# A change to a kernel

A Trainium2 kernel in raw Bass. Each change is traced through the code before it is run; then its result is given, and at the end why.

## The inputs

From the reference program:

~~~python
kernel_name = 'mk_early_fusion_d2_tok_img512_r4_6f2d3e'
~~~

The reference program's inputs, by name, type and shape:

~~~text
x: float32 [32, 1, 128, 128]
txt: float32 [32, 77, 128]
L0_tok_W1_w: float32 [128, 256]
L0_tok_W1_b: float32 [128]
L0_tok_W1_sw: float32 [128, 256]
L0_tok_W1_sb: float32 [128]
L0_tok_W2_w: float32 [128, 256]
L0_tok_W2_b: float32 [128]
L0_tok_W2_sw: float32 [128, 256]
L0_tok_W2_sb: float32 [128]
L0_tok_W3_w: float32 [128, 128]
L0_tok_W3_b: float32 [128]
L0_tok_eps_in1: float32 [256]
L0_tok_eps_out1: float32 [128]
L0_tok_eps_in2: float32 [256]
L0_tok_eps_out2: float32 [128]
L0_attn_w_qkv: float32 [384, 128]
L0_attn_w_proj: float32 [128, 128]
L0_attn_b_proj: float32 [128]
L0_ffn_gfc1_w: float32 [128, 128]
L0_ffn_gfc1_b: float32 [128]
L0_ffn_gfc2_w: float32 [8, 128]
L0_ffn_gfc2_b: float32 [8]
L0_ffn_W1: float32 [512, 128]
L0_ffn_b1: float32 [512]
L0_ffn_W2: float32 [128, 512]
L0_ffn_b2: float32 [128]
L0_ffn_ln_g: float32 [128]
L0_ffn_ln_b: float32 [128]
L0_ffn_tv_W1: float32 [8, 512, 128]
L0_ffn_tv_b1: float32 [8, 512]
L0_ffn_tv_W2: float32 [8, 128, 512]
L0_ffn_tv_b2: float32 [8, 128]
L0_ffn_tv_ln_g: float32 [8, 128]
L0_ffn_tv_ln_b: float32 [8, 128]
L1_attn_Wq: float32 [128, 128]
L1_attn_bq: float32 [128]
L1_attn_Wk: float32 [128, 128]
L1_attn_bk: float32 [128]
L1_attn_Wv: float32 [128, 128]
L1_attn_bv: float32 [128]
L1_attn_Wp: float32 [128, 128]
L1_attn_bp: float32 [128]
L1_ffn_gate_w: float32 [8, 128]
L1_ffn_biases: float32 [8]
L1_ffn_w1: float32 [8, 128, 256]
L1_ffn_w3: float32 [8, 128, 256]
L1_ffn_w2: float32 [8, 256, 128]
L1_ffn_sw1: float32 [128, 256]
L1_ffn_sw3: float32 [128, 256]
L1_ffn_sw2: float32 [256, 128]
~~~

## The kernel

This version passes the check below. Parts that the changes do not touch are left out, as marked.

~~~python
from contextlib import ExitStack
import concourse.bass as bass
from concourse import mybir
P = 128
B, NP_, NT, D = 32, 64, 77, 128
N = NP_ + NT
T = B * N
NTAIL = N - P
CH = 376
NCH = T // CH
SUB = 94
NSUB = CH // SUB
H, HD = 8, 16
HT = H * NTAIL
E = 8
HID = 256
M = 384
MS = M // P
SPLIT = [0, 9, 18, 26, 32]
# ... lines 20 to 25 left out
RW = D + 2
# ... lines 27 to 36 left out
F = 512
# ... lines 38 to 44 left out
AX = mybir.AxisListType.X
F32 = mybir.dt.float32
F32R = mybir.dt.float32r
CONST = {}
_at = 0
for _name, _n in (("ident", 128), ("centre", 128), ("average", 128), ("pos", NP_), ("jmask", 8),
                  ("hmask", H), ("even", 1), ("odd", 1), ("pair", 64), ("vmask", 128), ("tmask", HT), ("dsel", NTAIL), ("rep", 72),
                  ("rank", E), ("tri", 128), ("ones", 128), ("row1", XT), ("row2", XT), ("tailrow", NG), ("region", E),
                  ("steps", CAP // M), ("before", E * E), ("which", E), ("first_of", E), ("turn", RT), ("nobody", 2 * MS)):
    CONST[_name] = (_at, _n)
    _at += _n
NCONST = _at
VECS = ["W1_b", "W1_sb", "W2_b", "W2_sb", "eps_out1", "eps_out2", "W3_b", "b_proj", "gfc1_b",
        "ln_g", "ln_b", "bq", "bk", "bv", "bp", "b1n", "b2n", "eo1", "eo2", "lng", "lnb", "bpn",
        "eps", "tmp0", "tmp1", "bqe", "bqo"]
VEC = {n: i for i, n in enumerate(VECS)}
SLOT = {n: i for i, n in enumerate(["W3", "gfc1", "proj", "v0", "Wq", "Wk", "Wv", "Wp",
                                    "n1a", "n1b", "n2a", "n2b", "gfc2", "gate", "tvg", "tvs"])}
# ... lines 63 to 69 stand in the diff
         "aux_set", "table", "ranks", "counts", "r_mm", "r_x", "r_tmm", "r_tx", "ranks_in", "bn", "mv_ready", "ln_rows", "rs_ready"]
NORMS = ["ln1", "ln2", "lnf", "lna"]
def is_known(u):
    return isinstance(u, int)
def reuse(eng, sem, u, depth):
    if is_known(u):
        if u >= depth:
            eng.wait_ge(sem, u - depth + 1)
    else:
        eng.wait_ge(sem, u - depth + 1)
def reuse3(eng, sem, u):
    if not is_known(u) or u >= 2:
        eng.wait_ge(sem, u * 3 - 3)
# ... lines 83 to 95 left out
def moe_steps(eng, body):
    last = NSH + RT - 1
    def at(g):
# ... lines 99 to 102 left out
    for g in range(NSH + 4):
        body(g, g % 2, *at(g))
# ... lines 105 to 108 left out
    for g in range(NSH + 4 + 2 * loops, last + 3):
        body(g, g % 2, *at(g))
def group_of(u):
    return next(g for g in range(NG) if u < SPLIT[g + 1])
def runs(c):
    found = []
    for i in range(MS * c, MS * c + MS):
# ... lines 116 to 118 left out
        elif found and found[-1][2] is not None:
            at, n, u, _ = found[-1]
            found[-1] = (at, n + 1, u, g)
# ... lines 122 to 124 left out
def tail_rows(g):
    return NTAIL * (SPLIT[g + 1] - SPLIT[g])
# ... lines 127 to 133 left out
def early_fusion(nc, x, txt, tok, attn0, ffn, attn1, moe, const, out):
    xs = nc.dram_tensor("rows_by_expert", (WHERE * M, RW), F32, kind="Internal").ap()
    yt = nc.dram_tensor("rows_by_token", (1 + 2 * HOMES + 2 * M, D), F32, kind="Internal").ap()
    with ExitStack() as ctx:
# ... lines 138 to 145 left out
        def S(name):
            if name not in sems:
                sems[name] = ctx.enter_context(nc.semaphore(name))
            return sems[name]
# ... lines 150 to 152 left out
        bank = [ps[0][:, :], ps[1][:, :]] + [ps3a[:, i, :] for i in range(3)] + [ps3b[:, i, :] for i in range(3)]
        hT = sb("hT", [P, T])
        xn = sb("xn", [P, T])
# ... lines 156 to 158 left out
        pq = sb("pq", [P, 2, P])
# ... lines 160 to 169 left out
        def take(n):
            a = used[0]
            used[0] += n
            assert used[0] <= arena.shape[1], used[0]
            return arena[:, a:a + n]
        ident = C("ident")
        xp = take(2 * 2048).rearrange("p (t r w c) -> p t r w c", t=2, r=16, w=8)
        xq = take(2 * 2048).rearrange("p (t w n) -> p t w n", t=2, w=8)
        xT = take(2 * 2048).rearrange("p (k n) -> p k n", k=2)
        wN = take(len(SLOT) * P).rearrange("p (s c) -> p s c", s=len(SLOT))
        wqk = take(2 * P).rearrange("p (s c) -> p s c", s=2)
        txn = take(B * D).rearrange("p (b d) -> p b d", b=B)
        sw = take(2 * 256).rearrange("p (k n) -> p k n", k=2)
        wraw = take(2 * 256).rearrange("p (k n) -> p k n", k=2)
        ei = take(2 * 256).rearrange("p (k n) -> p k n", k=2)
        ea = take(2 * 256).rearrange("p (k n) -> p k n", k=2)
        mish = take(2 * 5 * 512).rearrange("p (a k n) -> p a k n", a=2, k=5)
# ... lines 187 to 196 stand in the diff
        w1m = take(B * FW).rearrange("p (b f) -> p b f", b=B)
        w2m = take(B * F).rearrange("p (b f) -> p b f", b=B)
        tvc = sb("tvc", [P, 2, 1024], scope=early)
        tvb = sb("tvb", [E + 1, F + D], scope=early)
        g9 = sb("g9", [E + 1, B + 1], scope=early)
        gblk = sb("gblk", [P, 8, B], scope=early)
        gcol = sb("gcol", [72, B], scope=early)
        ghm = sb("ghm", [P, B], scope=early)
        merging = ctx.enter_context(ExitStack())
        mg_high = sb("mg_high", [P, 4, 256], F32R, scope=merging)
        mg_low = sb("mg_low", [P, 4, 256], F32R, scope=merging)
        gb_high = sb("gb_high", [P, 8 * B], F32R, scope=merging)
# ... lines 209 to 220 left out
        htail = sb("htail", [P, B * NTAIL])
        otail = sb("otail", [P, B * NTAIL])
# ... lines 223 to 252 left out
        b_q = take(2 * 2 * N).rearrange("p (k e n) -> p k e n", k=2, e=2)
        b_k = take(2 * N).rearrange("p (k n) -> p k n", k=2)
        b_qm = take(2 * HT).rearrange("p (k n) -> p k n", k=2)
        b_xt = take(2 * HT).rearrange("p (k n) -> p k n", k=2)
        b_ek = take(2 * HT).rearrange("p (k n) -> p k n", k=2)
        b_tt = take(2 * HT).rearrange("p (k n) -> p k n", k=2)
        b_v = take(2 * 2 * P).rearrange("p (k e n) -> p k e n", k=2, e=2)
        b_vt = take(2 * P).rearrange("p (k n) -> p k n", k=2)
        b_nm = take(2 * 9).rearrange("p (k h) -> p k h", k=2)
        b_s = take(2 * N).rearrange("p (k n) -> p k n", k=2)
        b_e = take(2 * 9 * N).rearrange("p (k h n) -> p k h n", k=2, h=9)
        b_et = take(2 * H * N).rearrange("p (k h n) -> p k h n", k=2, h=H)
        b_ett = take(2 * N).rearrange("p (k n) -> p k n", k=2)
        b_o = take(2 * N).rearrange("p (k n) -> p k n", k=2)
        b_wt = take(P)
# ... lines 268 to 279 left out
        yrow = sb("yrow", [P, 2, MS, D], scope=routed)
# ... lines 281 to 283 left out
        ysum = sb("ysum", [P, 2, XT, D])
        GB_, UB_, YB, XB, RB = (0, 2), (1, 3), 4, 5, 6
        def expert(part, kind, e, k):
            at = (HI13, LO13)[part] + kind * HID + k * P if kind < 2 else (HI2, LO2)[part] + k * P
            return wparts[:, e, at:at + P]
        def kind_part(part, kind):
            at = (HI13, LO13)[part] + kind * HID if kind < 2 else (HI2, LO2)[part]
            return wparts[:, :, at:at + HID]
# ... lines 292 to 295 left out
        def sample(buf, b):
            return buf[:, bass.ds(b * N, N)]
# ... lines 298 to 327 left out
        def _(sp):
            first = CONST["tri"][0]
            sp.dma_start(cst[:, 0:first], const[:, 0:first]).then_inc(S("const_in"), 16)
            for k, n in enumerate(("1", "2")):
# ... lines 332 to 337 left out
            for k, n in enumerate(("1", "2")):
# ... lines 339 to 358 left out
            sp.dma_start(tvb[0:E, F:F + D], ffn["tv_b2"]).then_inc(S("tvb_in"), 16)
            sp.dma_start(tvb[E:E + 1, 0:F], ffn["b1"].unsqueeze(0)).then_inc(S("tvb_in"), 16)
            sp.dma_start(tvb[E:E + 1, F:F + D], ffn["b2"].unsqueeze(0)).then_inc(S("tvb_in"), 16)
# ... lines 362 to 365 left out
            for w, (tv, base) in enumerate((("tv_W1", "W1"), ("tv_W2", "W2"))):
                tvr = ffn[tv].rearrange("e (j g) c -> (e j) (g c)", j=8)
                bsr = ffn[base].rearrange("(j g) c -> j (g c)", j=8)
                def load(n, r):
                    for half in range(2):
                        if not (is_known(n) and n == 0):
                            sp.wait_ge(S("mg_low"), n * 8 + (4 * r + 2 * half - 6))
                        at, cols = (n * 2 + (r - 8 * w)) * 1024 + 512 * half, slice(512 * half, 512 * half + 512)
                        sp.dma_start(tvc[0:64, r, cols], tvr[:, bass.ds(at, 512)]).then_inc(S(f"tv_in{r}{half}"), 16)
                        sp.dma_start(tvc[64:72, r, cols], bsr[:, bass.ds(at, 512)]).then_inc(S(f"tv_in{r}{half}"), 16)
# ... lines 376 to 383 left out
            for i, (dst, src) in enumerate(((m_w1, "w1"), (m_w3, "w3"))):
# ... lines 385 to 393 left out
            for k in range(2):
                sp.dma_start(y[k], zeros[:, 0:D].unsqueeze(1).to_broadcast([P, XT, D])).then_inc(S("yt_clear"), 16)
# ... lines 396 to 439 left out
            for c, (i0, n, u0, g) in enumerate(PARTS):
                for k in range(2):
                    sp.dma_start(ysum[:, k, i0:i0 + n], y[k, :, i0:i0 + n]).then_inc(S(f"y_in{c}"), 16)
            for c, (i0, n, u0, g) in enumerate(PARTS):
                if g is not None:
                    sp.wait_ge(S("o_done"), c + 1)
                    for v in range(SPLIT[g], SPLIT[g + 1]):
                        a = NTAIL * (v - SPLIT[g])
                        sp.dma_start(out[v, P:N], ysum[a:a + NTAIL, 1, i0 + n - 1]).then_inc(S("tails_stored"), 16)
# ... lines 449 to 453 left out
        def row1(u):
            return by_sample(xn)[:, u, 0:RW]
        def ln_pe(pe, name):
            done = NCH * NORMS.index(name)
            ln_a = ln_early if name in ("ln1", "ln2") else ln_late
            src = xn if name == "lnf" else hT
            follows = name == "lna"
            def body(t, r):
                if live(t, 0, NCH):
                    if t >= 4 or follows:
                        pe.wait_ge(S("ln_out"), t + (done - 3))
                    if name == "ln2" and t == 0:
                        pe.wait_ge(S("a_u_ready"), B)
                        pe.wait_ge(S("a_h"), -(-CH // N))
                    if name == "ln2" and t == 1:
                        pe.wait_ge(S("a_e_ready"), B)
                        pe.wait_ge(S("a_t_ready"), B)
                        pe.wait_ge(S("a_h"), B)
# ... lines 472 to 482 left out
        def ln_act(act, name):
# ... lines 484 to 486 left out
            for t in range(NCH + 2):
# ... lines 488 to 492 left out
                if live(t, 2, NCH):
                    q = (t - 2) % 4
                    act.wait_ge(S("ln_var_read"), t + (done - 1))
                    act.activation(ln_a[:, q, :], ln_a[:, q, :], ACT.Exp, scale=-0.5).then_inc(S("ln_rs"), 1)
                if live(t, 1, NCH):
                    q = (t - 1) % 4
                    act.wait_ge(S("ln_var"), t + done)
                    act.activation(ln_a[:, q, :], bank[4 + q % 2][:, 0:CH], ACT.Ln, bias=V("eps")).then_inc(S("ln_var_read"), 1)
        def ln_dve(dve, name):
# ... lines 502 to 506 left out
            def body(t, r):
# ... lines 508 to 512 left out
                if name != "lnf":
                    dve.tensor_tensor(chunk(xn, t), bank[r][:, 0:CH], ln_a[:, r, :], ALU.mult).then_inc(S("ln_out"), 1)
                else:
                    dve.scalar_tensor_tensor(chunk(xn, t), bank[r][:, 0:CH], V("lng"), ln_a[:, r, :], ALU.mult, ALU.mult).then_inc(S("ln_out"), 1)
                    dve.wait_ge(S("ln_out"), t + (done + 1))
                    dve.scalar_tensor_tensor(chunk(hT, t), chunk(xn, t), V("lnb"), chunk(hT, t), ALU.add, ALU.add).then_inc(S("lnf_added"), 1)
            for t in range(NCH):
                body(t, t % 4)
        @block.gpsimd
        def _(pool):
            pool.memset(V("eps"), LN_EPS).then_inc(S("eps_set"), 1)
            pool.memset(g9[:, B:B + 1], 1.0).then_inc(S("g9_ones"), 1)
            for c in range(4):
                pool.wait_ge(S("tok_n"), c + 1)
                pool.tensor_tensor(mish[:, c % 2, 4, :], mish[:, c % 2, 0, :], mish[:, c % 2, 2, :], ALU.mult).then_inc(S("tok_p"), 1)
            meet(pool, "ln1")
# ... lines 529 to 538 stand in the diff
                    for s in range(4):
                        pool.wait_ge(S("mg_high"), n * 8 + (4 * r + s + 1))
                        pool.tensor_tensor(mg_low[:, s, :], tvc[:, r, s * 256:(s + 1) * 256],
                                           mg_high[:, s, :].bitcast(F32), ALU.subtract).then_inc(S("mg_low"), 1)
            pool.wait_ge(S("mg_act"), 32)
            pool.wait_ge(S("mg_dve"), 32)
            def stage_w(t, r):
                reuse(pool, S("f_y"), t, 2)
                pool.tensor_copy(wst[:, r, F:2 * F], w2m[:, bass.ds(t, 1), :].rearrange("p a f -> p (a f)")).then_inc(S("f_w2"), 1)
            run_steps(pool, B, 0, stage_w, 2)
            meet(pool, "lnf")
            ids = [h.num for h in first_life]
            pool.sem_clear(range(min(ids), max(ids) + 1))
# ... lines 552 to 561 left out
            pool.tensor_copy(xr2[:, :, D + 1], C("row2")).then_inc(S("rows_set"), 1)
            for g in range(NG):
                i = SPLIT[g + 1] + g
                pool.tensor_copy(x1_t[:, g, D + 1:RW], C("row1")[:, i:i + 1]).then_inc(S("rows_set"), 1)
# ... lines 566 to 571 left out
            pool.tensor_copy(htail[:, :].rearrange("p (u n) -> p u n", n=NTAIL), by_sample(hT)[:, :, P:N]).then_inc(S("htail_set"), 1)
            normed(pool, "lna", NCH)
            def repeat_tail(u):
                reuse(pool, S("b_tl_done"), u, 2)
                pool.tensor_copy(b_xt[:, u % 2, :].rearrange("p (h n) -> p h n", h=H),
                                 xn[:, u * N + P:(u + 1) * N].unsqueeze(1).to_broadcast([P, H, NTAIL])).then_inc(S("b_xt_set"), 1)
            def masked_tail(u):
                pool.wait_ge(S("b_qk_ready"), u + 1)
                reuse(pool, S("b_st_done"), u, 2)
                pool.tensor_tensor(b_qm[:, u % 2, :].rearrange("p (a e n) -> p a e n", a=4, e=2),
                                   b_q[:, u % 2, :, P:N].unsqueeze(1).to_broadcast([P, 4, 2, NTAIL]),
                                   C("hmask").rearrange("p (a e) -> p a e", a=4).unsqueeze(3).to_broadcast([P, 4, 2, NTAIL]), ALU.mult).then_inc(S("b_qm_ready"), 1)
            def tail_keys(u):
# ... lines 585 to 588 left out
                pool.tensor_tensor(b_tt[0:HT, r, :].rearrange("p (h n) -> p h n", h=H), b_e[0:HT, r, 8, P:N].unsqueeze(1).to_broadcast([HT, H, NTAIL]),
                                   C("tmask", HT).rearrange("p (h n) -> p h n", h=H), ALU.mult).then_inc(S("b_tk_ready"), 1)
            def keep_tail(u):
                pool.wait_ge(S("b_o_ready"), u + 1)
                pool.tensor_copy(otail[:, u * NTAIL:(u + 1) * NTAIL], b_o[:, u % 2, P:N]).then_inc(S("otail_set"), 1)
            def normed_rows(i, src, dst, rows):
                pool.tensor_scalar(dst[:, 0:D], src, m_mv[0:rows, i, 0:1], m_rs[0:rows, i:i + 1], ALU.subtract, ALU.mult).then_inc(S("x1_set"), 1)
            def copied_rows(g, i, src, rows):
                pool.wait_ge(S("x1_set"), i + 1)
                pool.tensor_copy(xr2[0:rows, i, 0:D], src[:, 0:D]).then_inc(S("x2_set"), 1)
            def rows_of(g, i):
                if i == SPLIT[g + 1] + g:
                    return x1_t[0:tail_rows(g), g, :], ht_t[0:tail_rows(g), g, 0:D], tail_rows(g)
                return row1(i - g), kept(i - g).rearrange("p a d -> p (a d)"), P
            def make_rows(g, i):
# ... lines 604 to 607 left out
                if i < SPLIT[g + 1] + g:
                    pool.tensor_copy(dst[:, D + 1:RW], C("row1")[:, i:i + 1])
                copied_rows(g, i, dst, rows)
            def scatter(g, i):
# ... lines 612 to 616 left out
                for k, buf in enumerate((src, xr2[0:rows, i])):
# ... lines 618 to 650 left out
            for c, (i0, n, u0, g) in enumerate(PARTS):
# ... lines 652 to 655 left out
        def _(pe):
            pe.wait_ge(S("const_in"), 16)
            pe.wait_ge(S("psum_zero"), 8)
            def turn(units):
                for u in units:
# ... lines 661 to 673 left out
                    for i, (src, rows) in enumerate(srcs):
                        mm = pe.transpose(bank[5 + u % 3][:, i * rows:(i + 1) * rows], src, ident[0:rows, 0:rows])
                    mm.then_inc(S("turned"), 1)
            def product(c, j):
                for k in range(2):
                    mm = pe.matmul(bank[2 * (c % 2) + j], W(("n1", "n2")[j] + "ab"[k]), xT[:, k, 512 * c:512 * c + 512], start=k == 0, stop=k == 1)
                return mm
# ... lines 681 to 706 left out
            turn(TEXT[0:4])
            project(1)
            value(3)
            turn(TEXT[4:8])
            project(2)
            pe.wait_ge(S("turned_out"), len(turns))
            pe.wait_ge(S("vec_in"), 16 * 10)
            pe.matmul(bank[5][:, 0:P], wqk[:, 0, :], wqk[:, 1, :], start=True, stop=True)
            pe.matmul(bank[5][:, P:2 * P], wN[:, SLOT["v0"], :], W("proj"), start=True, stop=True)
            pe.wait_ge(S("wp_scaled"), 1)
            pe.matmul(bank[5][:, 2 * P:2 * P + 1], W("Wp"), V("bv"), start=True, stop=True).then_inc(S("wprod"), 1)
            project(3)
# ... lines 719 to 724 stand in the diff
                    reuse(pe, S("a_u_ready"), t, 1)
                    pe.matmul(bank[0][:, 0:N], pq[:, 0, :], sample(xn, t), start=True, stop=True).then_inc(S("a_u_done"), 1)
# ... lines 727 to 737 stand in the diff
                    pe.wait_ge(S("a_u_ready"), t)
# ... lines 739 to 750 stand in the diff
                    reuse(pe, S("a_h"), t - 4, 2)
# ... lines 752 to 758 stand in the diff
                if t < 4:
                    normed(pe, "ln2", 9 + t)
                reuse(pe, S("gh_done"), t, 4)
                pe.matmul(bank[t % 4][:, 0:GB], W("gfc1"), chunk(xn, t, GB), start=True, stop=True).then_inc(S("gh_mm"), 1)
            pe.wait_ge(S("gh_sum"), B // 2)
            pe.matmul(bank[4][0:E, 0:B], W("gfc2")[:, 0:E], ghm[:, :], start=True, stop=True).then_inc(S("g_mm"), 1)
            pe.wait_ge(S("g9_ready"), 2)
            pe.matmul(bank[5][0:72, 0:B], C("rep", E + 1), g9[:, 0:B], start=True, stop=True).then_inc(S("grep_mm"), 1)
            pe.wait_ge(S("tvb_in"), 64)
            for k in range(5):
                mm = pe.matmul(bank[6][:, k * B:(k + 1) * B], tvb[:, k * P:(k + 1) * P], g9[:, 0:B], start=True, stop=True, skip_group_check=True)
            mm.then_inc(S("bm_mm"), 1)
            pe.wait_ge(S("gblk_ready"), 1)
            def merge(n, r):
                for s in range(4):
# ... lines 774 to 776 left out
                    for k in range(2):
                        dst, at = bank[4 * r + s][:, k * 256:(k + 1) * 256], slice(k * P, (k + 1) * P)
                        pe.matmul(dst, mg_high[:, s, at], gb_high[:, :], start=True, stop=False, skip_group_check=True)
                        pe.matmul(dst, mg_high[:, s, at], gb_low[:, :], start=False, stop=False, skip_group_check=True)
                        mm = pe.matmul(dst, mg_low[:, s, at], gb_high[:, :], start=False, stop=True, skip_group_check=True)
                    mm.then_inc(S("mg_mm"), 1)
# ... lines 783 to 790 left out
            def ffn_step(t, r):
                if live(t, 0, B):
# ... lines 793 to 795 left out
                    for k in range(4):
                        mm = pe.matmul(bank[2 * r + k // 2][:, (k % 2) * N:(k % 2) * N + N], wst[:, r, k * P:(k + 1) * P],
                                       sample(xn, t), start=True, stop=True, skip_group_check=True)
                    mm.then_inc(S("f_mm"), 1)
                if live(t, 1, B):
# ... lines 801 to 805 left out
                    for k in range(4):
                        mm = pe.matmul(bank[4 + q][:, 0:N], wst[:, q, F + k * P:F + (k + 1) * P], hbuf[:, q, k, :],
                                       start=k == 0, stop=k == 3)
                    mm.then_inc(S("f_y"), 1)
# ... lines 810 to 815 left out
            def kept_tails(g):
# ... lines 817 to 820 left out
                m, at = tail_rows(g), slice(NTAIL * SPLIT[g], NTAIL * SPLIT[g + 1])
                pe.matmul(bank[1][0:m, 0:P + E], htail[:, at], idg[:, :], start=True, stop=False, skip_group_check=True)
                pe.matmul(bank[1][0:m, 0:P + E], otail[:, at], wpg[:, :], start=False, stop=True, skip_group_check=True).then_inc(S("r_tmm"), 1)
            def ranks(g, b, at):
                pe.wait_ge(S("counts"), g + 1)
                pe.matmul(bank[b][:, at:at + E], C("tri"), m_e[0][:, :], start=True, stop=True, skip_group_check=True)
                pe.matmul(bank[b][:, at + E:at + 2 * E], C("ones"), m_e[0][:, :], start=False, stop=True, skip_group_check=True).then_inc(S("ranks"), 1)
            def attn1_step(t):
# ... lines 829 to 840 left out
                if live(t, 5, B):
                    u = t - 5
                    o = bank[1][:, KEPT_AT:KEPT_AT + P + E]
                    pe.matmul(o, hT[:, u * N:u * N + P], idg[:, :], start=fresh, stop=False, skip_group_check=True)
                    pe.matmul(o, b_o[:, u % 2, 0:P], wpg[:, :], start=False, stop=True, skip_group_check=True).then_inc(S("b_hm_done"), 1)
                    fresh = False
                if live(t, 4, B):
# ... lines 848 to 850 left out
                    for at, left in ((0, b_v[:, r]), (N, None)):
                        for e in range(2):
                            for i in range(4):
                                rows = slice(32 * i, 32 * i + 32)
                                pe.matmul(bank[1][rows, at:at + N], C("pair")[:, 32 * e:32 * e + 32] if left is None else left[:, e, rows], b_et[:, r, 2 * i + e, :],
                                          start=fresh and e == 0 and at == 0, stop=False, skip_group_check=True)
                    pe.matmul(bank[1][:, 0:N], b_vt[0:HT, r, :], b_ett[0:HT, r, :], start=False, stop=True, skip_group_check=True)
                    pe.matmul(bank[1][:, N:2 * N], C("vmask", HT), b_ett[0:HT, r, :], start=False, stop=True, skip_group_check=True).then_inc(S("b_a_done"), 1)
                if live(t, 0, B) or live(t, 3, B):
                    at_least(pe, S("b_et_dve"), min(t - 2, B))
                    if live(t, 0, B):
                        xs_ = sample(xn, t)
# ... lines 863 to 868 left out
                        pe.matmul(bank[0][:, 0:N], W("Wq"), xs_, start=True, stop=True, skip_group_check=True)
                        mm = pe.matmul(bank[0][:, N:2 * N], W("Wk"), xs_, start=True, stop=True, skip_group_check=True)
                    if live(t, 3, B):
                        u = t - 3
                        mm = pe.matmul(bank[0][:, 2 * N:2 * N + P], xn[:, u * N:u * N + P], W("Wv"), start=True, stop=True, skip_group_check=True)
                    mm.then_inc(S("b_qkv_done"), 1)
                if live(t, 1, B):
                    pe.wait_ge(S("b_qk_ready"), t)
                    for h in (0, 2, 1, 3, 4, 6, 5, 7):
# ... lines 878 to 881 left out
                        mm = pe.matmul(bank[2 + i][:, e * N:e * N + N], b_q[rows, q, e, 0:P], b_k[rows, q, :], start=True, stop=True, skip_group_check=True)
                        if h == 7:
                            pe.wait_ge(S("b_qm_ready"), t)
                            mm = pe.matmul(bank[5][0:HT, 2 * N:3 * N], b_qm[:, q, :], b_k[:, q, :], start=True, stop=True, skip_group_check=True)
                            mm.then_inc(S("b_st_done"), 1)
                        elif e == 1:
                            mm.then_inc(S("b_s_done"), 1)
                if live(t, 2, B):
# ... lines 890 to 893 left out
                    for h in range(H):
                        mm = pe.transpose(bank[6 + h // 4][:, (h % 4) * P:(h % 4) * P + P], b_e[:, r, h, 0:P], ident)
                    mm.then_inc(S("b_t_done"), 1)
# ... lines 897 to 901 left out
                    pe.transpose(bank[0][:, 0:HT], b_e[0:HT, r, 8, 0:P], ident[0:HT, 0:HT])
                    pe.transpose(bank[0][0:HT, HT:HT + P], b_ek[:, r, :], ident)
                    pe.matmul(bank[0][0:HT, HT + P:HT + N], b_tt[0:HT, r, :], C("dsel", HT), start=True, stop=True, skip_group_check=True)
                    pe.wait_ge(S("b_xt_set"), u + 1)
                    pe.matmul(bank[0][0:HT, HT + N:HT + N + P], b_xt[:, r, :], W("Wv"), start=True, stop=True, skip_group_check=True).then_inc(S("b_tl_done"), 1)
# ... lines 907 to 909 left out
            pe.transpose(bank[0][:, P:2 * P], W("Wp"), ident).then_inc(S("gate_mm"), 1)
            pe.wait_ge(S("idg_set"), 2)
            pe.wait_ge(S("wt_set"), 1)
            pe.matmul(bank[0][:, 0:E], b_wt, idg[:, P:P + E], start=True, stop=True, skip_group_check=True)
            pe.matmul(bank[0][:, P:2 * P + E], V("bpn").to_broadcast([P, P]), idg[:, :], start=True, stop=True, skip_group_check=True).then_inc(S("bias_mm"), 1)
# ... lines 915 to 949 left out
            def turn_in(g, q):
                at_least(pe, S("x_lo"), g)
                if is_known(g) and g < NSH:
                    pe.wait_ge(S("x1_set"), MS * g + MS)
                    for at, n, u, k in runs(g):
                        for s in range(n):
                            src = x1_t[:, k, 0:D] if u is None else row1(u + s)[:, 0:D]
                            mm = pe.transpose(bank[XB][:, (at + s) * P:(at + s + 1) * P], src, ident)
                else:
                    at_least(pe, S(f"xrow_in{q}"), 8 * (g - NSH - q) + 16)
                    for s in range(MS):
                        mm = pe.transpose(bank[XB][:, s * P:(s + 1) * P], xrow[:, q, s, 0:D], ident)
                mm.then_inc(S("x_tp"), 1)
            def turn_out(g, q):
                at_least(pe, S("y_taken"), g + 1)
                at_least(pe, S("yrow"), g)
                for s in range(MS):
                    mm = pe.transpose(bank[RB][:, s * P:(s + 1) * P], yT[:, q, s * P:(s + 1) * P], ident)
                mm.then_inc(S("y_tp"), 1)
# ... lines 969 to 988 left out
        def _(act):
# ... lines 990 to 1002 left out
            def turned(units):
                for u in units:
                    kind, srcs, dst, rows = turns[u]
                    act.wait_ge(S("turned"), u + 1)
                    act.copy(dst, bank[5 + u % 3][:, 0:len(srcs) * rows].rearrange("p (a b) -> p a b", a=len(srcs))).then_inc(S("turned_out"), 1)
            def gate_bias(c):
# ... lines 1009 to 1011 left out
                act.activation(mish[:, c % 2, 0, :], bank[2 * (c % 2)], ACT.Identity, bias=V("b1n")).then_inc(S("tok_gb"), 1)
            def gate_exp(c):
                act.wait_ge(S("tok_m"), c + 1)
                act.activation(mish[:, c % 2, 1, :], mish[:, c % 2, 1, :], ACT.Exp).then_inc(S("tok_e"), 1)
            turned(X0[0:5])
            act.wait_ge(S("n_b"), 2)
            gate_bias(0)
            turned(X0[5:6])
            gate_exp(0)
            gate_bias(1)
            turned(X1)
            gate_exp(1)
            gate_bias(2)
            gate_exp(2)
            gate_bias(3)
            turned(TEXT[0:4])
# ... lines 1028 to 1042 stand in the diff
                    act.copy(a_v[:, (r - 3) % 2].rearrange("p m n -> p (m n)"), bank[7][:, 0:2 * P]).then_inc(S("a_v_ready"), 1)
                if live(t, 1, B):
# ... lines 1045 to 1052 stand in the diff
            for t in range(B // 2):
                act.wait_ge(S("gh_mm"), t + 1)
                reuse(act, S("gh_sum"), t, 4)
                act.activation(gate_hidden(t).rearrange("p a n -> p (a n)"), bank[t % 4][:, 0:GB], ACT.Relu, bias=V("gfc1_b")).then_inc(S("gh_done"), 1)
            for w in range(2):
                with act.Fori(4 * w, 4 * w + 4) as n:
                    for r in range(2):
                        for s in (0, 2):
                            act.wait_ge(S("mg_mm"), n * 8 + (4 * r + s + 1))
                            act.copy(merged_dst(w, n * 2 + (r - 8 * w), s),
                                     bank[4 * r + s].rearrange("p (g j b) -> p g j b", g=2, j=8)).then_inc(S("mg_act"), 1)
            act.wait_ge(S("bm_copied"), 1)
            act.wait_ge(S("mg_act"), 32)
            act.wait_ge(S("mg_dve"), 32)
            def ffn_step(t, r):
                if live(t, 0, B):
                    reuse(act, S("f_mm"), t, 2)
                    act.copy(wst[:, r, 0:F], w1m[:, bass.ds(t, 1), 0:F].rearrange("p a f -> p (a f)")).then_inc(S("f_w1"), 1)
                if live(t, 1, B):
# ... lines 1072 to 1074 left out
                    act.activation(hbuf[:, q, 0, :], bank[2 * q][:, 0:N], ACT.Relu, bias=merged_bias(t - 1, 0))
                    act.activation(hbuf[:, q, 1, :], bank[2 * q][:, N:2 * N], ACT.Relu, bias=merged_bias(t - 1, 1)).then_inc(S("f_h_act"), 1)
# ... lines 1077 to 1081 left out
            def attn1_step(t):
                r, q = t % 2, (t - 1) % 2
                if live(t, 0, B) or live(t, 3, B):
                    act.wait_ge(S("b_qkv_done"), t + 1)
                    if live(t, 0, B):
                        reuse(act, S("b_st_done"), t, 2)
                        act.activation(b_q[:, r, 0, :], bank[0][:, 0:N], ACT.Identity, bias=V("bqe"), scale=C("even"))
                        act.activation(b_q[:, r, 1, :], bank[0][:, 0:N], ACT.Identity, bias=V("bqo"), scale=C("odd"))
                        act.activation(b_k[:, r, :], bank[0][:, N:2 * N], ACT.Identity, bias=V("bk")).then_inc(S("b_qk_ready"), 1)
                    if live(t, 3, B):
                        u = t - 3
                        reuse(act, S("b_a_done"), u, 2)
                        for e in range(2):
                            ins = act.copy(b_v[:, u % 2, e, :].rearrange("p (a e d) -> p a e d", a=4, e=2)[:, :, e],
                                           bank[0][:, 2 * N:2 * N + P].rearrange("p (a e d) -> p a e d", a=4, e=2)[:, :, e])
                        ins.then_inc(S("b_v_ready"), 1)
                if live(t, 1, B):
                    reuse(act, S("b_tl_done"), t - 1, 2)
                    for h in range(9):
# ... lines 1101 to 1103 left out
                        if h < 8:
                            ins = act.activation(b_e[:, q, h, :], bank[2 + i][:, (h % 2) * N:(h % 2) * N + N], ACT.Exp, bias=b_nm[:, q, h:h + 1])
                        else:
                            ins = act.activation(b_e[0:HT, q, 8, :], bank[5][0:HT, 2 * N:3 * N], ACT.Exp, bias=b_nm[0:HT, q, 8:9])
                        if h in (1, 3, 5, 8):
                            ins.then_inc(S("b_e_ready"), 1)
                if live(t, 2, B):
# ... lines 1111 to 1113 left out
                    act.copy(b_et[:, r, 4:8, 0:P], bank[7].rearrange("p (h n) -> p h n", h=4)).then_inc(S("b_et_act"), 1)
            def inverse_deviation(g):
                i0, i1 = SPLIT[g] + g, SPLIT[g + 1] + g + 1
                act.wait_ge(S("mv_ready"), i1)
                act.activation(m_rs[:, i0:i1], m_mv[:, i0:i1, 1], ACT.Ln, bias=V("eps")).then_inc(S("ln_rows"), 1)
                act.wait_ge(S("ln_rows"), g + 1)
                act.activation(m_rs[:, i0:i1], m_rs[:, i0:i1], ACT.Exp, scale=-0.5).then_inc(S("rs_ready"), 1)
            def best_exps(g):
                act.wait_ge(S("top_ready"), g + 1)
                for k in range(2):
                    n = SPLIT[g + 1] - SPLIT[g] + 1
                    act.activation(m_1[k][:, 0:n], m_1[k][:, 0:n], ACT.Exp, scale=-1.0).then_inc(S("top_exp"), 1)
# ... lines 1126 to 1136 left out
            def split_x(g, q):
# ... lines 1138 to 1140 left out
                act.copy(x_hi[:, q, 0:n], src).then_inc(S("x_hi"), 1)
            def moe_act(g, r, now, prev, ahead, back):
                n = M
                for k in range(2):
                    u, s = 2 * g + k, 2 * r + k
                    if now:
# ... lines 1147 to 1151 left out
                        act.copy(h_hi[:, s, 0:n], h_f[:, s, 0:n]).then_inc(S("h_hi"), 1)
# ... lines 1153 to 1156 left out
                if prev:
                    at_least(act, S("dn"), 2 * g)
                    at_least(act, S("y_tp"), g - 2)
                    act.copy(yT[:, 1 - r, :], bank[YB][:, 0:M]).then_inc(S("y_taken"), 1)
# ... lines 1161 to 1163 left out
            for c, (i0, n, u0, g) in enumerate(PARTS):
# ... lines 1165 to 1170 left out
        def _(dve):
# ... lines 1172 to 1202 left out
            for c in range(4):
# ... lines 1204 to 1209 left out
                dve.reciprocal(m[:, 3, :], m[:, 3, :]).then_inc(S("tok_r"), 1)
# ... lines 1211 to 1220 left out
                if c == 1:
                    dve.wait_ge(S("turned_out"), len(X0) + len(X1))
                    dve.tensor_scalar(W("Wp"), W("Wp"), D ** -0.5, None, ALU.mult).then_inc(S("wp_scaled"), 1)
            dve.wait_ge(S("vec_in"), 16 * 10)
            for k, (v, n) in enumerate((("ln_g", "lng"), ("ln_b", "lnb"))):
                dve.tensor_scalar(tvln[:, k, :], W("tvg" if k == 0 else "tvs")[:, 0:E], V(v), None, ALU.subtract).then_inc(S("ln_d"), 1)
                dve.wait_ge(S("ln_d"), 3 * k + 1)
                dve.tensor_reduce(V(n), tvln[:, k, :], AX, ALU.add).then_inc(S("ln_d"), 1)
                dve.wait_ge(S("ln_d"), 3 * k + 2)
                dve.tensor_scalar(V(n), V(n), LN_MERGE, V(v), ALU.mult, ALU.add).then_inc(S("ln_d"), 1)
            to_stream(3)
            meet(dve, "ln1")
            ln_dve(dve, "ln1")
# ... lines 1234 to 1257 stand in the diff
            run_steps(dve, B, 4, attn0_step, 6)
            ln_dve(dve, "ln2")
            for t in range(B // 2):
                dve.wait_ge(S("gh_done"), t + 1)
                dve.tensor_reduce(ghm[:, 2 * t:2 * t + 2], gate_hidden(t), AX, ALU.add).then_inc(S("gh_sum"), 1)
            dve.wait_ge(S("g9_in"), 16)
            dve.wait_ge(S("g_mm"), 1)
            dve.memset(g9[:, 0:B], 1.0).then_inc(S("g9_ready"), 1)
            dve.wait_ge(S("g9_ready"), 1)
            dve.tensor_scalar(g9[0:E, 0:B], bank[4][0:E, 0:B], 1.0 / N, g9[0:E, B:B + 1], ALU.mult, ALU.add).then_inc(S("g9_ready"), 1)
            dve.wait_ge(S("grep_mm"), 1)
            dve.tensor_copy(gcol[:, :], bank[5][0:72, 0:B]).then_inc(S("gcol_ready"), 1)
            dve.wait_ge(S("gcol_ready"), 1)
# ... lines 1271 to 1285 left out
            def take(w, n, r, s):
                dve.wait_ge(S("mg_mm"), n * 8 + (4 * r + s + 1))
                dve.tensor_copy(merged_dst(w, n * 2 + (r - 8 * w), s),
                                bank[4 * r + s].rearrange("p (g j b) -> p g j b", g=2, j=8)).then_inc(S("mg_dve"), 1)
            def merge(w, n, last=False):
                for r in range(2):
                    following = (n, 1) if r == 0 else (n + 1, 0)
                    for s in range(4):
                        if not (last and r == 1):
                            high(*following, s)
                        if s % 2 == 1:
                            take(w, n, r, s)
# ... lines 1298 to 1305 left out
            def ffn_step(t, r):
# ... lines 1307 to 1312 left out
                if live(t, 1, B):
                    q = (r - 1) % 2
                    dve.wait_ge(S("f_y"), t)
                    dve.scalar_tensor_tensor(sample(xn, t - 1), bank[4 + q][:, 0:N], merged_bias(t - 1, 4), sample(xn, t - 1), ALU.add, ALU.add).then_inc(S("f_res"), 1)
# ... lines 1317 to 1322 left out
            for k, (n, m) in enumerate((("bqe", "even"), ("bqo", "odd"))):
                dve.tensor_tensor(V(n), V("bq"), C(m), ALU.mult).then_inc(S("bq_set"), 1)
            dve.wait_ge(S("gate_mm"), 1)
            dve.tensor_copy(idg[:, 0:P], ident).then_inc(S("idg_set"), 1)
# ... lines 1327 to 1346 left out
            def choose(g):
# ... lines 1348 to 1382 left out
                for onehot, val in ((one1, b_), (one2, tmp)):
                    settled()
                    done(dve.tensor_reduce(mx, val, AX, ALU.max))
# ... lines 1386 to 1393 left out
                    done(dve.tensor_reduce(held, onehot, AX, ALU.max))
# ... lines 1395 to 1416 left out
            def take_ranks(g, b, at):
                dve.wait_ge(S("ranks"), g + 1)
                dve.tensor_copy(m_rk[:, :], bank[b][:, at:at + 2 * E]).then_inc(S("ranks_in"), 1)
            def place(g):
# ... lines 1421 to 1436 left out
                done(dve.tensor_reduce(held, one1, AX, ALU.add))
                done(dve.tensor_reduce(mx, one2, AX, ALU.add))
# ... lines 1439 to 1448 left out
                done(dve.reciprocal(best, best))
                done(dve.reciprocal(second, second))
# ... lines 1451 to 1455 left out
                done(dve.reciprocal(total, total))
# ... lines 1457 to 1459 left out
                dve.tensor_tensor(by_sample(xn)[:, a:a + nm, D], best[:, 0:nm], total[:, 0:nm], ALU.mult)
                dve.tensor_tensor(x1_t[:, g, D:D + 1], best[:, nm:nt], total[:, nm:nt], ALU.mult)
                dve.tensor_tensor(xr2[:, i0:i0 + nt, D], second, total, ALU.mult).then_inc(S("aux_set"), 1)
# ... lines 1463 to 1465 left out
            def attn1_step(t):
# ... lines 1467 to 1489 left out
                if live(t, 4, B):
                    u = t - 4
                    dve.wait_ge(S("b_a_done"), u + 1)
                    dve.reciprocal(b_s[:, r, :], bank[1][:, N:2 * N]).then_inc(S("b_rs"), 1)
# ... lines 1494 to 1508 left out
                if live(t, 1, B):
                    u = t - 1
                    for i in range(4):
# ... lines 1512 to 1516 left out
                        dve.tensor_reduce(b_nm[:, q, 2 * i:2 * i + n], bank[2 + i][:, 0:n * N].rearrange("p (h n) -> p h n", h=n), AX, ALU.max, negate=True).then_inc(S("b_nm_ready"), 1)
# ... lines 1518 to 1522 left out
                for g in range(NG):
                    if SPLIT[g + 1] - 1 == t - 5:
# ... lines 1525 to 1528 left out
                        deviations(SPLIT[g + 1] + g, ht_t[0:m, g, 0:D], m)
# ... lines 1530 to 1533 left out
            def last_group():
# ... lines 1535 to 1551 left out
                done(dve.tensor_reduce(tiles, m_n[:, :, :], AX, ALU.add))
                yield
                settled()
                done(dve.tensor_tensor(m_b[:, :, :], tiles.unsqueeze(1).to_broadcast([P, E, E]), C("before").rearrange("p (a b) -> p a b", a=E), ALU.mult))
                yield
                settled()
                done(dve.tensor_reduce(first_tile, m_b[:, :, :], AX, ALU.add))
# ... lines 1559 to 1580 left out
                done(dve.tensor_reduce(m_f[0:1, 0, 1:RT + 1], j1, AX, ALU.add))
                done(dve.tensor_reduce(m_f[0:1, 1, 0:RT], j2, AX, ALU.add))
# ... lines 1583 to 1612 left out
            def homes(j, q):
                at_least(dve, S(f"xrow_in{q}"), 8 * (j - q) + 16)
                dve.tensor_copy(share[:, bass.ds(j, 1), :, 0:2].rearrange("p a s c -> p (a s) c"), xrow[:, q, :, D:RW])
                dve.scalar_tensor_tensor(share[:, bass.ds(j, 1), :, 2].rearrange("p a s -> p (a s)"), xrow[:, q, :, D + 1], 0.0,
                                         C("nobody")[:, q * MS:(q + 1) * MS], ALU.is_equal, ALU.mult).then_inc(S("homes"), 1)
            def moe_dve(g, r, now, prev, ahead, back):
                for k in range(2):
# ... lines 1620 to 1629 left out
                    if k == 1 and back == "shared":
                        at_least(dve, S("y_tp"), g - 1)
                        for at, n, v, t in runs(g - 2):
                            dst = ht_t[:, t:t + 1, 0:D] if v is None else kept(v, n)
                            ins = dve.tensor_tensor(dst, bank[RB][:, at * P:(at + n) * P].rearrange("p (s d) -> p s d", s=n), dst, ALU.add)
                        ins.then_inc(S("yrow"), 1)
                    if k == 1 and back == "routed":
# ... lines 1637 to 1642 left out
                        dve.tensor_tensor(yrow[:, r], bank[RB][:, 0:M].rearrange("p (s d) -> p s d", s=MS),
                                          share[:, bass.ds(j, 1), :, 0].rearrange("p a s -> p (a s)").unsqueeze(2).to_broadcast([P, MS, D]), ALU.mult).then_inc(S("yrow"), 1)
# ... lines 1645 to 1653 left out
            for c, (i0, n, u0, g) in enumerate(PARTS):
# ... lines 1655 to 1663 left out
                if g is not None:
                    ins = dve.tensor_tensor(ysum[0:tail_rows(g), 1, i0 + m], ht_t[0:tail_rows(g), g, 0:D], ysum[0:tail_rows(g), 1, i0 + m], ALU.add)
# ... lines 1666 to 1670 left out
def shape_constants(np):
    c = np.zeros((P, NCONST), np.float32)
    def put(name, a):
        at, n = CONST[name]
        c[0:a.shape[0], at:at + n] = a
    p = np.arange(P)
    put("ident", np.eye(P))
# ... lines 1678 to 1680 left out
    div = np.exp(np.arange(0, D, 2, dtype=np.float32) * np.float32(-np.log(10000.0) / D))
    ang = pos * div
    put("pos", np.stack([np.sin(ang), np.cos(ang)], axis=-1).reshape(NP_, D).T)
# ... lines 1684 to 1689 left out
    put("vmask", ht[:, None] // NTAIL == p[None] // HD)
    put("tmask", ht[:, None] // NTAIL == ht[None] // NTAIL)
    put("dsel", ht[:, None] % NTAIL == np.arange(NTAIL)[None])
# ... lines 1693 to 1699 left out
    put("tailrow", p[:, None] < NTAIL * np.diff(SPLIT)[None])
# ... lines 1701 to 1713 left out
def kernel(**inputs):
# ... lines 1715 to 1726 left out
    out = nc.dram_tensor("out_0_dram", (B, N, D), F32, kind="ExternalOutput").ap()
# ... lines 1728 to 1730 left out
~~~

## The check

Each version is built for the chip and then run in the instruction-level simulator with its race detector on. The run must end, and the outputs must be finite and agree with the reference within bounds. A version can fail by a data race, a semaphore race, a deadlock, NaN or inf, wrong values, a read of memory that it has not written, or a refusal by the build. The simulator fills memory that was never written with NaN and refuses most reads of bytes that still belong to an earlier tile.

## Change 1, to the kernel above

~~~diff
--- before.py
+++ after.py
@@ -63,7 +63,7 @@
 MEETINGS = ["ln1", "lnf"]
 ONCE = ["tok_n", "tok_p", "tok_g", "tok_v", "tok_h", "tok_y", "tok_gb", "tok_e", "tok_x", "tok_m", "tok_d", "tok_r", "tok_q",
         "a_x_ready", "a_v_done", "a_u_done", "a_s_done", "a_t_done", "a_o_done", "a_u_ready", "a_v_ready", "a_e_ready",
-        "a_a_ready", "a_m_ready", "a_t_ready", "a_mx", "a_r", "a_rt", "a_h",
+        "a_a_ready", "a_m_ready", "a_t_ready", "a_pads", "a_r", "a_h",
         "gh_done", "gh_mm", "gh_sum", "mg_high", "mg_low", "mg_act", "mg_dve", "mg_mm", "turned", "turned_out", "noisy"]
 AGAIN = ["ug", "uu", "silu", "prod", "h_hi", "h_lo", "dn", "y_taken", "x_hi", "x_lo", "x_tp", "y_tp", "yrow", "homes", "homei_set",
          "scattered", "y_out0", "y_out1", "w13_in0", "w13_in1", "w2_in0", "w2_in1", "xrow_in0", "xrow_in1", "o_done", "y_pair", "y_odd",
@@ -187,10 +187,10 @@
         tokx = take(2 * 512).rearrange("p (k n) -> p k n", k=2)
         tvln = sb("tvln", [P, 2, E], scope=early)
         used[0] = 0
-        a_u = take(2 * N).rearrange("p (k n) -> p k n", k=2)
-        a_x = take(2 * N).rearrange("p (k n) -> p k n", k=2)
+        a_u = take(2 * 2 * P).rearrange("p (k n) -> p k n", k=2)
+        a_x = take(2 * 2 * P).rearrange("p (k n) -> p k n", k=2)
         a_v = take(2 * 2 * P).rearrange("p (k m n) -> p k m n", k=2, m=2)
-        a_e = take(2 * 2 * N).rearrange("p (k m n) -> p k m n", k=2, m=2)
+        a_e = take(2 * 2 * 2 * P).rearrange("p (k m n) -> p k m n", k=2, m=2)
         a_t = take(2 * 2 * N).rearrange("p (k m n) -> p k m n", k=2, m=2)
         a_m = take(2 * 6).rearrange("p (k m) -> p k m", k=2)
         used[0] = 0
@@ -529,10 +529,14 @@
             pool.memset(tvc[64:P, :, :], 0.0).then_inc(S("tvc_zero"), 1)
             pool.memset(gblk[64:P, :, :], 0.0).then_inc(S("tvc_zero"), 1)
             pool.wait_ge(S("tvc_zero"), 2)
+            pool.memset(a_u[:, :, N:], 0.0).then_inc(S("a_pads"), 1)
+            pool.memset(a_x[:, :, N:], 0.0).then_inc(S("a_pads"), 1)
+            pool.memset(a_e[:, :, :, :], 0.0).then_inc(S("a_pads"), 1)
+            pool.memset(a_m[:, :, :], 1.0).then_inc(S("a_pads"), 1)
             normed(pool, "ln1", NCH)
             def stage0(t, r):
                 reuse(pool, S("a_v_done"), t, 2)
-                pool.tensor_copy(a_x[:, r, :], sample(xn, t)).then_inc(S("a_x_ready"), 1)
+                pool.tensor_copy(a_x[:, r, 0:N], sample(xn, t)).then_inc(S("a_x_ready"), 1)
             run_steps(pool, B, 0, stage0, 2)
             with pool.Fori(0, 8) as n:
                 for r in range(2):
@@ -719,6 +723,7 @@
             meet(pe, "ln1")
             ln_pe(pe, "ln1")
             normed(pe, "ln1", 9)
+            pe.wait_ge(S("a_pads"), 4)
             def attn0_step(t, r):
                 q = (r - 1) % 2
                 if live(t, 0, B):
@@ -727,11 +732,9 @@
                 if live(t, 3, B):
                     pe.wait_ge(S("a_a_ready"), t - 2)
                     reuse(pe, S("a_t_ready"), t - 3, 2)
-                    tp = bank[5 + q]
-                    pe.transpose(tp[:, 0:P], a_e[:, q, 0, 0:P], ident)
-                    pe.transpose(tp[:, P:N], a_e[0:NTAIL, q, 1, 0:P], ident[0:NTAIL, 0:NTAIL])
-                    pe.transpose(tp[0:NTAIL, N:N + P], a_e[:, q, 0, P:N], ident)
-                    pe.transpose(tp[0:NTAIL, N + P:2 * N], a_e[0:NTAIL, q, 1, P:N], ident[0:NTAIL, 0:NTAIL]).then_inc(S("a_t_done"), 1)
+                    for i, (m, at) in enumerate(((0, 0), (1, 0), (0, P), (1, P))):
+                        mm = pe.transpose(bank[5 + q][:, i * P:(i + 1) * P], a_e[:, q, m, at:at + P], ident)
+                    mm.then_inc(S("a_t_done"), 1)
                 if live(t, 1, B):
                     if is_known(t) and t == 1:
                         normed(pe, "ln1", NCH)
@@ -739,12 +742,12 @@
                     reuse(pe, S("a_e_ready"), t - 1, 2)
                     sc = bank[1 + q]
                     pe.matmul(sc[:, 0:N], a_u[:, q, 0:P], sample(xn, t - 1), start=True, stop=True)
-                    pe.matmul(sc[0:NTAIL, N:2 * N], a_u[:, q, P:N], sample(xn, t - 1), start=True, stop=True, skip_group_check=True).then_inc(S("a_s_done"), 1)
+                    pe.matmul(sc[:, N:2 * N], a_u[:, q, P:], sample(xn, t - 1), start=True, stop=True, skip_group_check=True).then_inc(S("a_s_done"), 1)
                 if live(t, 3, B):
                     pe.wait_ge(S("a_x_ready"), t - 2)
                     reuse(pe, S("a_v_ready"), t - 3, 1)
                     pe.matmul(bank[7][:, 0:P], a_x[:, q, 0:P], pq[:, 1, :], start=True, stop=True)
-                    pe.matmul(bank[7][0:NTAIL, P:2 * P], a_x[:, q, P:N], pq[:, 1, :], start=True, stop=True, skip_group_check=True).then_inc(S("a_v_done"), 1)
+                    pe.matmul(bank[7][:, P:2 * P], a_x[:, q, P:], pq[:, 1, :], start=True, stop=True, skip_group_check=True).then_inc(S("a_v_done"), 1)
                 if live(t, 4, B):
                     pe.wait_ge(S("a_v_ready"), t - 3)
                     pe.wait_ge(S("a_t_ready"), t - 3)
@@ -752,7 +755,7 @@
                     o = bank[3 + r][:, 0:N]
                     pe.matmul(o, W("v0"), sample(xn, t - 4), start=True, stop=False)
                     pe.matmul(o, a_v[:, r, 0, :], a_t[:, r, 0, :], start=False, stop=False)
-                    pe.matmul(o, a_v[0:NTAIL, r, 1, :], a_t[0:NTAIL, r, 1, :], start=False, stop=True).then_inc(S("a_o_done"), 1)
+                    pe.matmul(o, a_v[:, r, 1, :], a_t[:, r, 1, :], start=False, stop=True).then_inc(S("a_o_done"), 1)
             run_steps(pe, B, 4, attn0_step, 6)
             ln_pe(pe, "ln2")
             for t in range(B // 2):
@@ -1028,15 +1031,17 @@
             turned(TEXT[4:8])
             gate_exp(3)
             act.wait_ge(S("wprod"), 1)
-            act.copy(pq[:, :, :], bank[5][:, 0:2 * P].rearrange("p (a b) -> p a b", a=2))
+            act.activation(pq[:, 0, :], bank[5][:, 0:P], ACT.Copy, scale=D ** -0.5)
+            act.copy(pq[:, 1, :], bank[5][:, P:2 * P])
             act.activation(V("bpn"), bank[5][:, 2 * P:2 * P + 1], ACT.Identity, bias=V("bp"))
             meet(act, "ln1")
             ln_act(act, "ln1")
+            act.wait_ge(S("a_pads"), 4)
             def attn0_step(t, r):
                 if live(t, 0, B):
                     act.wait_ge(S("a_u_done"), t + 1)
                     reuse(act, S("a_s_done"), t, 2)
-                    act.copy(a_u[:, r, :], bank[0][:, 0:N]).then_inc(S("a_u_ready"), 1)
+                    act.copy(a_u[:, r, 0:N], bank[0][:, 0:N]).then_inc(S("a_u_ready"), 1)
                 if live(t, 3, B):
                     act.wait_ge(S("a_v_done"), t - 2)
                     reuse(act, S("a_o_done"), t - 3, 2)
@@ -1045,8 +1050,8 @@
                     q = (r - 1) % 2
                     act.wait_ge(S("a_m_ready"), t)
                     reuse(act, S("a_t_done"), t - 1, 2)
-                    act.activation(a_e[:, q, 0, :], bank[1 + q][:, 0:N], ACT.Exp, bias=a_m[:, q, 0:1], scale=D ** -0.5, accum_out=a_m[:, q, 2:3])
-                    act.activation(a_e[0:NTAIL, q, 1, :], bank[1 + q][0:NTAIL, N:2 * N], ACT.Exp, bias=a_m[0:NTAIL, q, 1:2], scale=D ** -0.5,
+                    act.activation(a_e[:, q, 0, 0:N], bank[1 + q][:, 0:N], ACT.Exp, bias=a_m[:, q, 0:1], accum_out=a_m[:, q, 2:3])
+                    act.activation(a_e[0:NTAIL, q, 1, 0:N], bank[1 + q][0:NTAIL, N:2 * N], ACT.Exp, bias=a_m[0:NTAIL, q, 1:2],
                                    accum_out=a_m[0:NTAIL, q, 3:4]).then_inc(S("a_e_ready"), 1)
             run_steps(act, B, 3, attn0_step, 4)
             ln_act(act, "ln2")
@@ -1234,24 +1239,20 @@
             def attn0_step(t, r):
                 if live(t, 2, B):
                     dve.wait_ge(S("a_e_ready"), t - 1)
-                    dve.reciprocal(a_m[:, r, 4:5], a_m[:, r, 2:3]).then_inc(S("a_r"), 1)
-                    dve.reciprocal(a_m[0:NTAIL, r, 5:6], a_m[0:NTAIL, r, 3:4]).then_inc(S("a_rt"), 1)
+                    dve.reciprocal(a_m[:, r, 4:6], a_m[:, r, 2:4]).then_inc(S("a_r"), 1)
                     dve.wait_ge(S("a_r"), t - 1)
-                    dve.tensor_scalar(a_e[:, r, 0, :], a_e[:, r, 0, :], a_m[:, r, 4:5], None, ALU.mult)
-                    dve.wait_ge(S("a_rt"), t - 1)
-                    dve.tensor_scalar(a_e[0:NTAIL, r, 1, :], a_e[0:NTAIL, r, 1, :], a_m[0:NTAIL, r, 5:6], None, ALU.mult).then_inc(S("a_a_ready"), 1)
+                    dve.tensor_scalar(a_e[:, r, 0, 0:N], a_e[:, r, 0, 0:N], a_m[:, r, 4:5], None, ALU.mult)
+                    dve.tensor_scalar(a_e[0:NTAIL, r, 1, 0:N], a_e[0:NTAIL, r, 1, 0:N], a_m[0:NTAIL, r, 5:6], None, ALU.mult).then_inc(S("a_a_ready"), 1)
                 if live(t, 1, B):
                     q = (r - 1) % 2
                     dve.wait_ge(S("a_s_done"), t)
                     reuse(dve, S("a_e_ready"), t - 1, 2)
-                    dve.tensor_reduce(a_m[:, q, 0:2], bank[1 + q][:, 0:2 * N].rearrange("p (a n) -> p a n", a=2), AX, ALU.max, negate=True).then_inc(S("a_mx"), 1)
-                    dve.wait_ge(S("a_mx"), t)
-                    dve.tensor_scalar(a_m[:, q, 0:2], a_m[:, q, 0:2], D ** -0.5, None, ALU.mult).then_inc(S("a_m_ready"), 1)
+                    dve.tensor_reduce(a_m[:, q, 0:2], bank[1 + q][:, 0:2 * N].rearrange("p (a n) -> p a n", a=2), AX, ALU.max, negate=True).then_inc(S("a_m_ready"), 1)
                 if live(t, 3, B):
                     q = (r - 3) % 2
                     dve.wait_ge(S("a_t_done"), t - 2)
                     reuse(dve, S("a_o_done"), t - 3, 2)
-                    dve.tensor_copy(a_t[:, q].rearrange("p m n -> p (m n)"), bank[5 + q][:, 0:2 * N]).then_inc(S("a_t_ready"), 1)
+                    dve.tensor_copy(a_t[:, q], bank[5 + q].rearrange("p (m n) -> p m n", m=2)[:, :, 0:N]).then_inc(S("a_t_ready"), 1)
                 if live(t, 4, B):
                     dve.wait_ge(S("a_o_done"), t - 3)
                     dve.scalar_tensor_tensor(sample(hT, t - 4), bank[3 + r][:, 0:N], V("b_proj"), sample(hT, t - 4), ALU.add, ALU.add).then_inc(S("a_h"), 1)
~~~

### Trace

1. Hunks in order.
- `ONCE`: `"a_mx"` and `"a_rt"` leave and `"a_pads"` enters.
- Arena: `a_u` and `a_x` become [P,2,256] and `a_e` becomes [P,2,2,256].
- Pool: four memsets increment `a_pads`; `stage0` writes `a_x[:, r, 0:N]`.
- PE: a wait on `a_pads` >= 4; four full 128x128 transposes into `bank[5+q]`; full-width tails in `sc`, bank 7 and `o`.
- ACT: `pq[:, 0]` takes the factor D**-0.5; a wait on `a_pads`; `a_u` and `a_e` are written in 0:N; the Exp scale goes.
- DVE: one reciprocal on 4:6; `a_rt` and `a_mx` go; `tensor_reduce` increments `a_m_ready`; the `a_t` copy reads a strided bank.

2. Constants: N = 141, NTAIL = 13, a bank holds 512 fp32 values.
Arena words: a_u 0–511, a_x 512–1023, a_v 1024–1535, a_e 1536–2559, a_t 2560–3123, a_m 3124–3135. It ended at 2216 before.
`xp = take(2 * 2048)` covers 0–4095 and `wN` begins at 12288, so growth stays over `xp`. The next reset puts `w1m` at 0 with B*FW words, so that overlay covered this range already.

3. Can the pool memsets hit `xp` while it is still read? They follow `meet(pool, "ln1")`; PE, ACT and DVE also call `meet(…, "ln1")` after their token phases.
The body of `meet` is left out. Its other use, `meet(pool, "lnf")`, directly precedes `pool.sem_clear(range(...))`, which makes sense only as a meeting of all users. The old ACT write of `a_u` into the same words lay behind the same meeting, though also behind the layer norm. No printed line shows a later reader of `xp`.

4. Names: `ONCE` counts 13+9+7+11 = 40 before and 39 after. `AGAIN` counts 15+12+13 = 40.
If second-life names are paired with first-life handles, the last, `rs_ready`, has no partner. `S(name)` creates any missing name, and the total number of semaphores is then the same as before: one fewer in the first list, one created later. The pairing lines are left out, so a length check there cannot be excluded; no printed line has one.

5. Pad ordering. Each memset increments `a_pads` by 1, so 4 means all four completed. PE waits for 4 before its first `a_u` read, ACT for 4 before its first `a_e` write.
DVE has no direct wait. Its first write into `a_m`, at t=1, follows `a_s_done` >= 1, which PE raises after its own `a_pads` wait. Its first read of columns 2:4 follows `a_e_ready` >= 1, from ACT. The order is transitive and closed.
Deadlock? Before the memsets pool waits only on its own `tvc_zero` in the printed part, and nothing there waits on attn0. Clear.

6. Do the pads stay as set? `a_u` and `a_x` are written only in 0:N, so 141–255 remain 0. In `a_e`, ACT writes block 0 columns 0:141 and partitions 0:13 of block 1; the DVE scaling touches the same ranges. The rest remains 0 for all 32 samples, both slots included.
`a_m[13:, :, 3]` stays 1.0, because `accum_out` writes `a_m[0:NTAIL, q, 3:4]` alone, so its reciprocal is finite.

7. Transposes. (m,at) = (0,0),(1,0),(0,128),(1,128) land at columns 0,128,256,384 of one bank. All 512 columns fit in 2 KiB.
Columns 0–140 hold keys 0–127 by queries 0–140; columns 256–396 hold keys 128–255 by the same queries, with rows 13 and up equal to zero. `rearrange("p (m n) -> p m n", m=2)[:, :, 0:N]` picks exactly those: [P,2,141] into `a_t[:, q]`.
At t=3, q=0: PE waits for `a_a_ready` >= 1 and writes bank 5; DVE reads it after `a_t_done` >= 1. At t=5 the same bank is rewritten after `reuse(pe, a_t_ready, 2, 2)`, which asks for 1. At t=34, sample 31 uses bank 6 after a count of 30.

8. Scores. `sc[:, N:2 * N]` now gets 128 rows from `a_u[:, q, P:]`; rows 13 and up are 0. The second `start=True` in the bank clears written bits only, and by the Trainium skill's PSUM page the first product's data stays, with nothing accumulating onto it later. The end column is 282, below 512.
Bank 7 takes 256 columns in the same way; `a_v[13:, …, 1, :]` is zero. The third product of `o` has K = 128: 13 real terms plus zero times zero. `a_t` is copied on all 128 partitions, so nothing unwritten is read.

9. Scaling. Formerly bias was the negated maximum times D**-0.5 and Exp scaled the scores. Now `pq[:, 0, :]` carries D**-0.5, so the scores arrive scaled and the negated maximum serves as bias directly. `pq[:, 0]` has the single printed use in `bank[0][:, 0:N]`. `pq[:, 1]` stays unscaled for the value path. The result equals the old one up to fp32 rounding. `ACT.Copy` with an immediate scale has ScalarE's func(scale·x) form; PSUM in, SBUF out is legal.

10. Removed waits. `a_rt` guarded the second reciprocal; now `reciprocal(a_m[:, r, 4:6]…)` produces both, and `wait_ge(a_r, t - 1)` asks 1 at t=2, 16 at t=17, 32 at t=33, equal to the increments. `a_mx` guarded the multiply that no longer exists.
The increment of `a_a_ready` sits on the second `tensor_scalar`. Does it cover the first? VectorE's queue is strict FIFO by the PSUM page, and the first scaling had no increment in the old text either, with a wait between that did not concern it. In this kernel DVE's `aux_set` likewise follows three writes with one increment on the last.

11. Reuse of `a_m`: the reduce for sample u waits for `a_e_ready` >= u-1, so Exp u-2 has read its bias. ACT writing columns 2:4 for u waits for `a_m_ready` >= u+1, raised by DVE after the reciprocal of u-2. Closed. For `a_e`, Exp u waits for `a_t_done` >= u-1, so the wider transposes of u-2 are over. For `a_x`, stage0 waits for `a_v_done`, which sits on the second, wider matmul.

12. Banks: the wide transposes use banks 5 and 6 alone; `sc` has 1 and 2, `o` 3 and 4, value 7. The layer norm's bank 5 is released by `normed(pe, "ln1", NCH)` at t=1, before t=3.

13. Weighing: no fault follows from the printed lines. The riskiest new access is the early memset of the arena and the reads of its pads; `meet(pool, "ln1")` and the two `a_pads` waits close it. What remains is the hidden pairing of 40 names with 39. The forecast is a pass.

Verdict before the run: it passes the check (chance of passing: 83 in 100).

### Result

The version passed the check. It also gave the right result on a Trainium2 chip.

## Why change 1 passed

A near version failed with a data race:

~~~text
RaceCondition: Serialization hazard (Pool instruction with Q7 core 0 writing SBUF partitions 64-79 then Pool instruction with Q7 core 4 writing SBUF partitions 64-79): the earlier instruction is Pool instruction #13 and engine Pool is only synchronized with Pool instructions through #11 when the current instruction issues; two Q7 cores both reading, or both writing, the same 16 SBUF partitions at the same time can corrupt data and hang the Pool engine (seen on trn2 hardware). Make the Pool engine wait for the earlier instruction's completion before it issues the current one.
Earlier instruction:
[cut]
~~~

From that version to this one:

~~~diff
--- before.py
+++ after.py
@@ -529,9 +529,9 @@
             pool.memset(tvc[64:P, :, :], 0.0).then_inc(S("tvc_zero"), 1)
             pool.memset(gblk[64:P, :, :], 0.0).then_inc(S("tvc_zero"), 1)
+            pool.wait_ge(S("tvc_zero"), 2)
             pool.memset(a_u[:, :, N:], 0.0).then_inc(S("a_pads"), 1)
             pool.memset(a_x[:, :, N:], 0.0).then_inc(S("a_pads"), 1)
             pool.memset(a_e[:, :, :, :], 0.0).then_inc(S("a_pads"), 1)
             pool.memset(a_m[:, :, :], 1.0).then_inc(S("a_pads"), 1)
-            pool.wait_ge(S("tvc_zero"), 2)
             normed(pool, "ln1", NCH)
             def stage0(t, r):
~~~

The easiest break is Pool against itself. `pool.memset(tvc[64:P, :, :], 0.0)` and `pool.memset(gblk[64:P, :, :], 0.0)` start at partition 64, so Q7 core 0 writes partitions 64-79. The new pad memsets of `a_u`, `a_x`, `a_e` and `a_m` start at partition 0, so there core 4 writes 64-79.

The rule comes from the message: two cores must not both read, or both write, the same 16 partitions at once, so Pool must wait for the earlier instruction's completion. The GPSIMD page of the Trainium skill supports it: consecutive Pool instructions are no barrier between cores.

In the passing version `pool.wait_ge(S("tvc_zero"), 2)` stands before the first pad memset, and both memsets at 64 have completed by then. The near version had that wait after the four pads. Its message reports core 0, then core 4, on 64-79, with Pool instruction #13 unordered and synchronization reaching only #11. The operands are cut; likely #13 is the `gblk` memset and the later one the `a_u` memset.

Before the change the same wait stood ahead of the `stage0` copies and kept those full-width writes apart from the memsets at 64. Accesses by PE and ACT are closed by `wait_ge(S("a_pads"), 4)`, and DVE through `a_s_done` and `a_e_ready`.

The trace in hindsight. Steps 5 to 11 carried the pass: pad order, zero padding, moved scale, merged reciprocal. The risk that the near version exposes was never tested: nothing compared the cores of the memsets at 64 with those of the pads, and step 13 credits `meet` and `a_pads` alone.

Step 5 is false in "Before the memsets pool waits only on its own `tvc_zero` in the printed part": `pool.wait_ge(S("tok_n"), c + 1)` is printed too, and `meet(pool, "ln1")` stands there. Its conclusion of no deadlock holds.

Steps 3 and 4 rested on the hidden `meet` and name pairing; the run closes both for the checker. Step 10 took queue order for completion of the first scaling; the simulator accepted it and the chip gave the right result, but neither run proves that order in general.

To carry over. When full-partition Pool memsets are added after Pool instructions whose operand starts at partition 64, check that Pool waits for the earlier ones' completion first, because the Q7 cores count from each operand's start and so meet on the same partitions.
